# A change to a kernel

A Trainium2 kernel in Tile for eight cores. Each change is traced through the code before it is run; then its result is given, and at the end why.

## The inputs

From the reference program:

~~~python
kernel_name = 'mk_conv_preact_d1_conv_nchw384_624409'
_drawn_inputs = setup_float32
def setup_float32(seed: int = 0):
    np.random.seed(seed)
    _w = jnp.asarray
    def _rec_inputs():
        import jax
        import jax.numpy as jnp
        _gk = jax.random.key(0)
        x = -0.0001476 + 0.9999 * jax.random.normal(jax.random.fold_in(_gk, 1), (32, 384, 56, 56), jnp.float32)
        return x
    x = _rec_inputs()
    def _L0_conv_setup():
        import jax, jax.numpy as jnp
        import numpy as np
        B, C, H, W = (32, 384, 56, 56)
        key = jax.random.key(0)
        k1, k2, k3 = jax.random.split(key, 3)
        x = jax.random.normal(k1, (B, C, H, W), dtype=jnp.float32)
        weight = jax.random.normal(k2, (C, 1, H, 1), dtype=jnp.float32) * 0.02
        bias = jax.random.normal(k3, (C,), dtype=jnp.float32)
        return {'x': x, 'weight': weight, 'bias': bias}
    _L0_conv_all = _L0_conv_setup()
    _L0_conv_in = {k: v for k, v in _L0_conv_all.items() if k in ('weight', 'bias', )}
    del _L0_conv_all
    return {
        "x": x,
        "L0_conv_weight": _L0_conv_in["weight"],
        "L0_conv_bias": _L0_conv_in["bias"],
    }
def setup_float32(seed=0):
    import zlib
    import numpy as np
    out = dict(_drawn_inputs(seed))
    spreads = {}
    factors = {}
    for name, (base, spread) in spreads.items():
        noise = np.random.default_rng([zlib.crc32(name.encode()), seed]).standard_normal(out[name].shape)
        drawn = base * np.exp(spread * noise) if base else spread * noise
        out[name] = jnp.asarray(drawn.astype(out[name].dtype))
    for name, factor in factors.items():
        out[name] = (out[name] * factor).astype(out[name].dtype)
    return out
def setup_inputs():
    return {k: jnp.asarray(v).astype(jnp.bfloat16) for k, v in setup_float32(0).items()}
~~~

## The kernel

This version passes the check below.

~~~python
from concourse import mybir, bass
from concourse.libnrt import PhysicalAddress, logical_to_physical_core_id, get_dma_mask_from_physical
from concourse.masks import make_identity
NCORES = 8
B, C, H, W = 32, 384, 56, 56
F = H * W
CL = C // NCORES
GC = 12
NG = CL // GC
TPG = 3
WP = W // 2
S = 2
EPS = 1e-5
def input_shard_spec():
    ax = ("core_a", "core_b", "hbm")
    return {
        "x": (None, ax, None, None),
        "L0_conv_weight": (ax, None, None, None),
        "L0_conv_bias": (ax,),
    }
def kernel(tc, ins, outs):
    nc = tc.nc
    bf = mybir.dt.bfloat16
    f32 = mybir.dt.float32
    A = mybir.AluOpType
    AF = mybir.ActivationFunctionType
    PE, ACT, POOL, SP = (mybir.EngineType.PE, mybir.EngineType.Activation, mybir.EngineType.Pool, mybir.EngineType.SP)
    out = outs[0]
    x, wgt, bias = ins["x"], ins["L0_conv_weight"], ins["L0_conv_bias"]
    groups = [list(range(NCORES))]
    pid = nc.sync.partition_id()
    def x_rows(t, c0):
        return t[:, c0:c0 + 4].rearrange("b c h w -> c b (h w)")
    with (
        tc.sbuf_pool(name="const", bufs=1) as const,
        tc.sbuf_pool(name="xin", bufs=6) as xin,
        tc.sbuf_pool(name="work", bufs=2) as work,
        tc.sbuf_pool(name="small", bufs=4) as small,
        tc.psum_pool(name="pt", bufs=2) as ptp,
        tc.psum_pool(name="po", bufs=2) as pop,
        tc.psum_pool(name="ps", bufs=1) as psp,
        tc.tile_pool(name="dram", bufs=1, space=bass.MemoryType.DRAM) as dram,
    ):
        wd = dram.tile([CL, 2 * H], bf, name="wd")
        cblk = const.tile([2 * H, CL, 2 * H], bf, name="cblk")
        ident = const.tile([128, 128], bf, name="ident")
        sel = const.tile([128, 128], f32, name="sel")
        biasb = const.tile([128, CL // 4], bf, name="biasb")
        biasf = const.tile([128, CL // 4], f32, name="biasf")
        slots = [[const.tile([128, F], bf, name=f"slot{s}_{r}") for r in range(NCORES - 1)] for s in range(S)]
        def load_group(g):
            ts = []
            for t in range(TPG):
                xt = xin.tile([128, F], bf, name="xt")
                nc.sync.dma_start(out=xt[:], in_=x_rows(x, g * GC + 4 * t))
                ts.append(xt)
            return ts
        xts = {0: load_group(0)}
        wsrc = wgt[:, :, :, :].rearrange("c a h b -> c (a h b)")
        nc.scalar.dma_start(out=wd[:, 0:H], in_=wsrc)
        nc.scalar.dma_start(out=wd[:, H:2 * H], in_=wsrc)
        nc.gpsimd.memset(cblk[:], 0.0)
        wdap = wd[:, :]
        for w2 in range(2):
            win = bass.AP(wdap.tensor, wdap.offset + 1, [[1, H], [2 * H, CL], [1, H]])
            nc.scalar.dma_start(out=cblk[w2::2, :, w2 * H:(w2 + 1) * H], in_=win)
        for q in range(4):
            bsrc = bass.AP(bias[:].tensor, bias[:].offset + q, [[0, 32], [4, CL // 4], [1, 1]])
            nc.scalar.dma_start(out=biasb[32 * q:32 * q + 32, :].unsqueeze(2), in_=bsrc)
        nc.vector.tensor_copy(biasf[:], biasb[:])
        make_identity(nc, ident[:])
        selv = sel[:]
        nc.vector.memset(selv, 0.0)
        for d in range(-3, 4):
            nc.gpsimd.affine_select(out=selv, in_=selv, compare_op=A.not_equal, fill=1.0 / GC, base=32 * d,
                                    pattern=[[-1, 128]], channel_multiplier=1)
        for g in range(NG):
            xt3 = xts.pop(g)
            if g + 1 < NG:
                xts[g + 1] = load_group(g + 1)
            pst = psp.tile([128, 2], f32, name="pst")
            for t in range(TPG):
                bst = small.tile([128, 7, 6], f32, name="bst")
                for i in range(7):
                    nc.vector.bn_stats(out=bst[:, i, :], in_=xt3[t][:, i * 448:(i + 1) * 448])
                mv = small.tile([128, 2], f32, name="mv")
                nc.vector.bn_aggr(out=mv[:], in_=bst[:])
                nc.vector.scalar_tensor_tensor(out=mv[:, 1:2], in0=mv[:, 0:1], scalar=mv[:, 0:1], in1=mv[:, 1:2],
                                               op0=A.mult, op1=A.add)
                nc.tensor.matmul(pst[:], lhsT=sel[:], rhs=mv[:], start=(t == 0), stop=(t == TPG - 1))
            gm = small.tile([128, 2], f32, name="gm")
            nc.vector.tensor_copy(gm[:], pst[:])
            nv = small.tile([128, 1], f32, name="nv")
            nc.vector.scalar_tensor_tensor(out=nv[:], in0=gm[:, 0:1], scalar=gm[:, 0:1], in1=gm[:, 1:2],
                                           op0=A.mult, op1=A.subtract)
            va = small.tile([128, 1], f32, name="va")
            nc.vector.tensor_scalar(out=va[:], in0=nv[:], scalar1=-1.0, scalar2=0.0, op0=A.mult, op1=A.max)
            rstd = small.tile([128, 1], f32, name="rstd")
            nc.vector.tensor_scalar(out=va[:], in0=va[:], scalar1=EPS, scalar2=None, op0=A.add)
            sd = small.tile([128, 1], f32, name="sd")
            nc.scalar.activation(out=sd[:], in_=va[:], func=AF.Sqrt)
            nc.vector.reciprocal(out=rstd[:], in_=sd[:])
            for t in range(TPG):
                k = g * TPG + t
                xt = xt3[t]
                xn = work.tile([128, F], bf, name="xn")
                nc.vector.tensor_scalar(out=xn[:], in0=xt[:], scalar1=gm[:, 0:1], scalar2=rstd[:],
                                        op0=A.subtract, op1=A.mult)
                xnv = xn[:].rearrange("p (m w) -> p w m", w=WP)
                xT = work.tile([2 * H, WP, 128], bf, name="xT")
                for w0 in range(0, WP, 8):
                    nw = min(8, WP - w0)
                    pt = ptp.tile([2 * H, 8, 128], bf, name="pt")
                    for j in range(nw):
                        nc.tensor.transpose(pt[:, j, :], xnv[:, w0 + j, :], ident[:])
                    nc.scalar.copy(out=xT[:, w0:w0 + nw, :], in_=pt[:, 0:nw, :])
                ot = work.tile([128, F], bf, name="ot")
                otv = ot[:].rearrange("p (h v w) -> p h v w", v=2, w=WP)
                xv = xt[:].rearrange("p (h v w) -> p v w h", v=2, w=WP)
                for w0 in range(0, WP, 8):
                    nb = min(2, (WP - w0) // 4)
                    po = pop.tile([128, 2, 512], f32, name="po")
                    for bk in range(nb):
                        w1 = w0 + 4 * bk
                        pov = po[:, bk, 0:448].rearrange("p (v w h) -> p v w h", v=2, w=4)
                        nc.tensor.matmul(pov, lhsT=ident[:], rhs=xv[:, :, w1:w1 + 4, ::-1],
                                         start=True, stop=False, skip_group_check=True)
                        for j in range(4):
                            for q in range(4):
                                nc.tensor.matmul(pov[32 * q:32 * q + 32, :, j, :],
                                                 lhsT=xT[:, w1 + j, 32 * q:32 * q + 32],
                                                 rhs=cblk[:, 4 * k + q, :],
                                                 start=False, stop=(j == 3), skip_group_check=True,
                                                 tile_position=(0, 32 * q))
                        src = pov.rearrange("p v w h -> p h v w")[:, ::-1]
                        dst = otv[:, :, :, w1:w1 + 4]
                        if bk == 0:
                            nc.vector.tensor_scalar(out=dst, in0=src, scalar1=biasf[:, k:k + 1], scalar2=None, op0=A.add)
                        else:
                            nc.scalar.activation(out=dst, in_=src, func=AF.Identity, bias=biasf[:, k:k + 1], scale=1.0)
                sl = slots[k % S]
                with tc.collective(replica_groups=groups, shared_outs=[s[:] for s in sl], sems=1,
                                   stream=f"s{k % S}", alternate_barrier_sems=True) as cc:
                    (recv,) = cc.sems
                    for arm in tc.SwitchCoreId([POOL], n=128):
                        r = arm.logical % NCORES
                        base = arm.logical - r
                        tp = logical_to_physical_core_id(base)
                        ta = PhysicalAddress.from_phys(tp, node_id=arm.node_id_4)
                        if r:
                            cc.remote_dma(sl[r - 1][:], ot[:], remote_sem=recv, pid=ta.pnc, routing_id=ta.rid,
                                          dma_engine_mask=get_dma_mask_from_physical(arm.pa.phys, tp))
                        else:
                            cc.wait_entry_barrier(synchronizes=[])
                            n = sum(bin(get_dma_mask_from_physical(logical_to_physical_core_id(base + i), tp)).count("1")
                                    for i in range(1, NCORES))
                            cc.wait_inc(recv, n, acquire=[s[:] for s in sl])
                with tc.If(pid == 0):
                    nc.sync.dma_start(out=x_rows(out, 4 * k), in_=ot[:])
                    for r in range(1, NCORES):
                        nc.sync.dma_start(out=x_rows(out, r * CL + 4 * k), in_=sl[r - 1][:])
~~~

## The check

Each version is built for the chip and then run in the instruction-level simulator with its race detector on. The run must end, and the outputs must be finite and agree with the reference within bounds. A version can fail by a data race, a semaphore race, a deadlock, NaN or inf, wrong values, a read of memory that it has not written, or a refusal by the build. The simulator fills memory that was never written with NaN and refuses most reads of bytes that still belong to an earlier tile. Tile gives a tile its slot at its first write; tiles of one tag take their slots in the order in which the code first writes them, while other ready work may be reordered; a deadlock over slots is found when the kernel is built. The race detector takes semaphore waits and drains, with what follows from them, as order. Queue order serves between TensorE's matmuls and transposes, except in the row-tile case below; on another engine it does not order a compute instruction's write after an earlier compute instruction's read, whatever the distance. It also counts as data races, when nothing orders them, two engines on one PSUM bank and 32-partition quadrant, reads included; two matmuls from different row tiles of one tiling mode into one bank and quadrant; and two Pool instructions in which different Q7 cores both read or both write the same 16 partitions, the cores being counted from each operand's start partition. A wait on an engine's compute instruction covers its earlier compute instructions. Most reads of SBUF or PSUM bytes last written under another tensor's name are refused, padding included.

## Change 1, to the kernel above

~~~diff
--- before.py
+++ after.py
@@ -4,158 +4,255 @@
 NCORES = 8
 B, C, H, W = 32, 384, 56, 56
 F = H * W
-CL = C // NCORES
 GC = 12
-NG = CL // GC
 TPG = 3
 WP = W // 2
+FP = 128 * WP
 S = 2
 EPS = 1e-5
+CH = 392
+DVE_CH = (0, 1, 4, 5, 6)
+ACT_CH = ((2, 2), (7, 1))
+OFFS = (0, 8, 15, 22, 24)
+SENDERS = (tuple(range(1, 8)),) * 4 + ((6, 7),)
+NG = len(OFFS)
 def input_shard_spec():
-    ax = ("core_a", "core_b", "hbm")
-    return {
-        "x": (None, ax, None, None),
-        "L0_conv_weight": (ax, None, None, None),
-        "L0_conv_bias": (ax,),
-    }
+    return {}
 def kernel(tc, ins, outs):
     nc = tc.nc
     bf = mybir.dt.bfloat16
     f32 = mybir.dt.float32
     A = mybir.AluOpType
     AF = mybir.ActivationFunctionType
-    PE, ACT, POOL, SP = (mybir.EngineType.PE, mybir.EngineType.Activation, mybir.EngineType.Pool, mybir.EngineType.SP)
+    PE, ACT, DVE, POOL = (mybir.EngineType.PE, mybir.EngineType.Activation, mybir.EngineType.DVE, mybir.EngineType.Pool)
     out = outs[0]
     x, wgt, bias = ins["x"], ins["L0_conv_weight"], ins["L0_conv_bias"]
     groups = [list(range(NCORES))]
-    pid = nc.sync.partition_id()
-    def x_rows(t, c0):
-        return t[:, c0:c0 + 4].rearrange("b c h w -> c b (h w)")
+    pid = nc.sync.snap(nc.sync.partition_id(), min_val=0, max_val=NCORES - 1)
+    def rows(t, c0):
+        return t.rearrange("b c h w -> c b (h w)")
     with (
         tc.sbuf_pool(name="const", bufs=1) as const,
         tc.sbuf_pool(name="xin", bufs=6) as xin,
+        tc.sbuf_pool(name="otp", bufs=3) as otp,
         tc.sbuf_pool(name="work", bufs=2) as work,
         tc.sbuf_pool(name="small", bufs=4) as small,
-        tc.psum_pool(name="pt", bufs=2) as ptp,
-        tc.psum_pool(name="po", bufs=2) as pop,
+        tc.psum_pool(name="pt", bufs=3) as ptp,
+        tc.psum_pool(name="po", bufs=4) as pop,
         tc.psum_pool(name="ps", bufs=1) as psp,
         tc.tile_pool(name="dram", bufs=1, space=bass.MemoryType.DRAM) as dram,
     ):
-        wd = dram.tile([CL, 2 * H], bf, name="wd")
-        cblk = const.tile([2 * H, CL, 2 * H], bf, name="cblk")
+        wd = dram.tile([C, 2 * H], bf, name="wd")
+        cblks = [const.tile([2 * H, GC, 2 * H], bf, name=f"cblk{i}") for i in range(2)]
+        xns = [const.tile([128, FP], bf, name=f"xn{i}") for i in range(2)]
         ident = const.tile([128, 128], bf, name="ident")
         sel = const.tile([128, 128], f32, name="sel")
-        biasb = const.tile([128, CL // 4], bf, name="biasb")
-        biasf = const.tile([128, CL // 4], f32, name="biasf")
+        selb = const.tile([128, 128], f32, name="selb")
+        selq = const.tile([4, 128], bf, name="selq")
+        epst = const.tile([128, 1], f32, name="epst")
+        junk = const.tile([128, 2 * CH], bf, name="junk")
+        biasq = const.tile([4, NG * TPG], bf, name="biasq")
+        biasf = const.tile([128, NG * TPG], f32, name="biasf")
         slots = [[const.tile([128, F], bf, name=f"slot{s}_{r}") for r in range(NCORES - 1)] for s in range(S)]
-        def load_group(g):
-            ts = []
-            for t in range(TPG):
-                xt = xin.tile([128, F], bf, name="xt")
-                nc.sync.dma_start(out=xt[:], in_=x_rows(x, g * GC + 4 * t))
-                ts.append(xt)
-            return ts
-        xts = {0: load_group(0)}
+        xts = {}
+        def load_tile(g, t, parts=1):
+            xt = xin.tile([128, F], bf, name="xt")
+            src = x[:, bass.ds(pid * GC + (OFFS[g] * GC + 4 * t), 4)].rearrange("b c h w -> c b (h w)")
+            n = F // parts
+            for i in range(parts):
+                nc.sync.dma_start(out=xt[:, i * n:(i + 1) * n], in_=src[:, :, i * n:(i + 1) * n])
+            xts[g * TPG + t] = xt
+        def load_par(g):
+            cb = cblks[g % 2]
+            v = wd[bass.ds(pid * GC + OFFS[g] * GC, GC), 1:1 + H]
+            for w2 in range(2):
+                win = bass.AP(v.tensor, v.offset, [[1, H], [2 * H, GC], [1, H]])
+                nc.sync.dma_start(out=cb[w2::2, :, w2 * H:(w2 + 1) * H], in_=win)
+            bsrc = bias[bass.ds(pid * GC + OFFS[g] * GC, GC)].rearrange("(t q) -> q t", q=4).unsqueeze(2)
+            nc.sync.dma_start(out=biasq[:, g * TPG:(g + 1) * TPG].unsqueeze(2), in_=bsrc)
+        for t in range(TPG):
+            load_tile(0, t, parts=2)
         wsrc = wgt[:, :, :, :].rearrange("c a h b -> c (a h b)")
         nc.scalar.dma_start(out=wd[:, 0:H], in_=wsrc)
         nc.scalar.dma_start(out=wd[:, H:2 * H], in_=wsrc)
-        nc.gpsimd.memset(cblk[:], 0.0)
-        wdap = wd[:, :]
-        for w2 in range(2):
-            win = bass.AP(wdap.tensor, wdap.offset + 1, [[1, H], [2 * H, CL], [1, H]])
-            nc.scalar.dma_start(out=cblk[w2::2, :, w2 * H:(w2 + 1) * H], in_=win)
-        for q in range(4):
-            bsrc = bass.AP(bias[:].tensor, bias[:].offset + q, [[0, 32], [4, CL // 4], [1, 1]])
-            nc.scalar.dma_start(out=biasb[32 * q:32 * q + 32, :].unsqueeze(2), in_=bsrc)
-        nc.vector.tensor_copy(biasf[:], biasb[:])
+        for cb in cblks:
+            nc.vector.memset(cb[:], 0.0)
+        for xn in xns:
+            nc.vector.memset(xn[:, F:], 0.0)
+        nc.vector.memset(epst[:], EPS)
+        nc.vector.memset(sel[:], 0.0)
+        nc.vector.memset(selq[:], 1.0)
         make_identity(nc, ident[:])
-        selv = sel[:]
-        nc.vector.memset(selv, 0.0)
         for d in range(-3, 4):
-            nc.gpsimd.affine_select(out=selv, in_=selv, compare_op=A.not_equal, fill=1.0 / GC, base=32 * d,
-                                    pattern=[[-1, 128]], channel_multiplier=1)
-        for g in range(NG):
-            xt3 = xts.pop(g)
-            if g + 1 < NG:
-                xts[g + 1] = load_group(g + 1)
-            pst = psp.tile([128, 2], f32, name="pst")
-            for t in range(TPG):
-                bst = small.tile([128, 7, 6], f32, name="bst")
-                for i in range(7):
-                    nc.vector.bn_stats(out=bst[:, i, :], in_=xt3[t][:, i * 448:(i + 1) * 448])
-                mv = small.tile([128, 2], f32, name="mv")
-                nc.vector.bn_aggr(out=mv[:], in_=bst[:])
-                nc.vector.scalar_tensor_tensor(out=mv[:, 1:2], in0=mv[:, 0:1], scalar=mv[:, 0:1], in1=mv[:, 1:2],
-                                               op0=A.mult, op1=A.add)
-                nc.tensor.matmul(pst[:], lhsT=sel[:], rhs=mv[:], start=(t == 0), stop=(t == TPG - 1))
+            nc.gpsimd.affine_select(out=sel[:], in_=sel[:], compare_op=A.not_equal, fill=len(DVE_CH) * CH / (F * GC),
+                                    base=32 * d, pattern=[[-1, 128]], channel_multiplier=1)
+        nc.gpsimd.affine_select(out=selq[:], in_=selq[:], compare_op=A.is_ge, fill=0.0, base=0,
+                                pattern=[[1, 128]], channel_multiplier=-32)
+        nc.gpsimd.affine_select(out=selq[:], in_=selq[:], compare_op=A.is_ge, fill=0.0, base=31,
+                                pattern=[[-1, 128]], channel_multiplier=32)
+        nc.gpsimd.tensor_scalar(out=selb[:], in0=sel[:], scalar1=1.0 / (len(DVE_CH) * CH), scalar2=None, op0=A.mult)
+        load_par(0)
+        for t in range(TPG):
+            load_tile(1, t)
+        load_par(1)
+        stats = {}
+        norm = {}
+        xTs = {}
+        def stat(g, t):
+            xt = xts[g * TPG + t]
+            bst = small.tile([128, len(DVE_CH), 6], f32, name="bst")
+            for i, c in enumerate(DVE_CH):
+                nc.vector.bn_stats(out=bst[:, i, :], in_=xt[:, c * CH:(c + 1) * CH])
+            acc = small.tile([128, 4], f32, name="acc")
+            for i, (c, n) in enumerate(ACT_CH):
+                src = xt[:, c * CH:(c + n) * CH]
+                nc.scalar.activation(out=junk[:, 0:n * CH], in_=src, func=AF.Identity, accum_out=acc[:, 2 * i:2 * i + 1])
+                nc.scalar.activation(out=junk[:, 0:n * CH], in_=src, func=AF.Square,
+                                     accum_out=acc[:, 2 * i + 1:2 * i + 2])
+            mv = small.tile([128, 2], f32, name="mv")
+            nc.vector.bn_aggr(out=mv[:], in_=bst[:])
+            nc.vector.scalar_tensor_tensor(out=mv[:, 1:2], in0=mv[:, 0:1], scalar=mv[:, 0:1], in1=mv[:, 1:2],
+                                           op0=A.mult, op1=A.add)
+            stats.setdefault(g, []).append((mv, acc))
+        def fin(g):
+            pst = psp.tile([128, 512], f32, name="pst")
+            st = stats.pop(g)
+            for t, (mv, acc) in enumerate(st):
+                nc.tensor.matmul(pst[:, 0:2], lhsT=selb[:], rhs=acc[:, 0:2], start=(t == 0), stop=False)
+                nc.tensor.matmul(pst[:, 0:2], lhsT=selb[:], rhs=acc[:, 2:4], start=False, stop=False)
+                nc.tensor.matmul(pst[:, 0:2], lhsT=sel[:], rhs=mv[:], start=False, stop=(t == TPG - 1))
             gm = small.tile([128, 2], f32, name="gm")
-            nc.vector.tensor_copy(gm[:], pst[:])
+            nc.vector.tensor_copy(gm[:], pst[:, 0:2])
             nv = small.tile([128, 1], f32, name="nv")
             nc.vector.scalar_tensor_tensor(out=nv[:], in0=gm[:, 0:1], scalar=gm[:, 0:1], in1=gm[:, 1:2],
                                            op0=A.mult, op1=A.subtract)
             va = small.tile([128, 1], f32, name="va")
             nc.vector.tensor_scalar(out=va[:], in0=nv[:], scalar1=-1.0, scalar2=0.0, op0=A.mult, op1=A.max)
+            sd = small.tile([128, 1], f32, name="sd")
+            nc.scalar.activation(out=sd[:], in_=va[:], func=AF.Sqrt, bias=epst[:])
             rstd = small.tile([128, 1], f32, name="rstd")
-            nc.vector.tensor_scalar(out=va[:], in0=va[:], scalar1=EPS, scalar2=None, op0=A.add)
-            sd = small.tile([128, 1], f32, name="sd")
-            nc.scalar.activation(out=sd[:], in_=va[:], func=AF.Sqrt)
             nc.vector.reciprocal(out=rstd[:], in_=sd[:])
-            for t in range(TPG):
-                k = g * TPG + t
-                xt = xt3[t]
-                xn = work.tile([128, F], bf, name="xn")
-                nc.vector.tensor_scalar(out=xn[:], in0=xt[:], scalar1=gm[:, 0:1], scalar2=rstd[:],
-                                        op0=A.subtract, op1=A.mult)
-                xnv = xn[:].rearrange("p (m w) -> p w m", w=WP)
-                xT = work.tile([2 * H, WP, 128], bf, name="xT")
-                for w0 in range(0, WP, 8):
-                    nw = min(8, WP - w0)
-                    pt = ptp.tile([2 * H, 8, 128], bf, name="pt")
-                    for j in range(nw):
-                        nc.tensor.transpose(pt[:, j, :], xnv[:, w0 + j, :], ident[:])
-                    nc.scalar.copy(out=xT[:, w0:w0 + nw, :], in_=pt[:, 0:nw, :])
-                ot = work.tile([128, F], bf, name="ot")
-                otv = ot[:].rearrange("p (h v w) -> p h v w", v=2, w=WP)
-                xv = xt[:].rearrange("p (h v w) -> p v w h", v=2, w=WP)
-                for w0 in range(0, WP, 8):
-                    nb = min(2, (WP - w0) // 4)
-                    po = pop.tile([128, 2, 512], f32, name="po")
-                    for bk in range(nb):
-                        w1 = w0 + 4 * bk
-                        pov = po[:, bk, 0:448].rearrange("p (v w h) -> p v w h", v=2, w=4)
-                        nc.tensor.matmul(pov, lhsT=ident[:], rhs=xv[:, :, w1:w1 + 4, ::-1],
-                                         start=True, stop=False, skip_group_check=True)
-                        for j in range(4):
-                            for q in range(4):
-                                nc.tensor.matmul(pov[32 * q:32 * q + 32, :, j, :],
-                                                 lhsT=xT[:, w1 + j, 32 * q:32 * q + 32],
-                                                 rhs=cblk[:, 4 * k + q, :],
-                                                 start=False, stop=(j == 3), skip_group_check=True,
-                                                 tile_position=(0, 32 * q))
-                        src = pov.rearrange("p v w h -> p h v w")[:, ::-1]
-                        dst = otv[:, :, :, w1:w1 + 4]
-                        if bk == 0:
-                            nc.vector.tensor_scalar(out=dst, in0=src, scalar1=biasf[:, k:k + 1], scalar2=None, op0=A.add)
-                        else:
-                            nc.scalar.activation(out=dst, in_=src, func=AF.Identity, bias=biasf[:, k:k + 1], scale=1.0)
-                sl = slots[k % S]
-                with tc.collective(replica_groups=groups, shared_outs=[s[:] for s in sl], sems=1,
-                                   stream=f"s{k % S}", alternate_barrier_sems=True) as cc:
+            norm[g] = (gm, rstd)
+        def finbias(g):
+            pb = psp.tile([128, 512], f32, name="pst")
+            nc.tensor.matmul(pb[:, 0:TPG], lhsT=selq[:], rhs=biasq[:, g * TPG:(g + 1) * TPG], start=True, stop=True)
+            nc.scalar.copy(out=biasf[:, g * TPG:(g + 1) * TPG], in_=pb[:, 0:TPG])
+        def normalize(k):
+            gm, rstd = norm[k // TPG]
+            xt, xn = xts[k], xns[k % 2]
+            parts = ((0, 8), (8, 28)) if k == 0 else ((0, 28),)
+            for a, b in parts:
+                nc.vector.tensor_scalar(out=xn[:, 0:F].rearrange("p (m w) -> p m w", w=WP)[:, :, a:b],
+                                        in0=xt[:].rearrange("p (m w) -> p m w", w=WP)[:, :, a:b],
+                                        scalar1=gm[:, 0:1], scalar2=rstd[:], op0=A.subtract, op1=A.mult)
+        def transposes(k):
+            xnv = xns[k % 2][:].rearrange("p (m w) -> p w m", w=WP)
+            xT = work.tile([2 * H, WP, 128], bf, name="xT")
+            for i, w0 in enumerate(range(0, WP, 8)):
+                nw = min(8, WP - w0)
+                pt = ptp.tile([128, 8, 128], bf, name="pt")
+                for j in range(nw):
+                    nc.tensor.transpose(pt[:, j, :], xnv[:, w0 + j, :], ident[:])
+                if k == 0 and i % 2 == 1:
+                    nc.vector.tensor_copy(out=xT[:, w0:w0 + nw, :], in_=pt[0:2 * H, 0:nw, :])
+                else:
+                    nc.scalar.copy(out=xT[:, w0:w0 + nw, :], in_=pt[0:2 * H, 0:nw, :])
+            xTs[k] = xT
+        def conv(k):
+            g, t = divmod(k, TPG)
+            xt, xT, cb = xts.pop(k), xTs.pop(k), cblks[g % 2]
+            ot = otp.tile([128, F], bf, name="ot")
+            otv = ot[:].rearrange("p (h v w) -> p h v w", v=2, w=WP)
+            xv = xt[:].rearrange("p (h v w) -> p v w h", v=2, w=WP)
+            xh = xt[:].rearrange("p (h v w) -> p h v w", v=2, w=WP)
+            bcol = biasf[:, k:k + 1]
+            for i, w1 in enumerate(range(0, WP, 4)):
+                on_act = i in (2, 5)
+                po = pop.tile([128, 512], f32, name="po")
+                pov = po[:, 0:448].rearrange("p (v w h) -> p v w h", v=2, w=4)
+                if on_act:
+                    nc.tensor.matmul(pov, lhsT=ident[:], rhs=xv[:, :, w1:w1 + 4, ::-1],
+                                     start=True, stop=False, skip_group_check=True)
+                for j in range(4):
+                    for q in range(4):
+                        nc.tensor.matmul(pov[32 * q:32 * q + 32, :, j, :],
+                                         lhsT=xT[:, w1 + j, 32 * q:32 * q + 32],
+                                         rhs=cb[:, 4 * t + q, :],
+                                         start=not on_act, stop=True, skip_group_check=True,
+                                         tile_position=(0, 32 * q))
+                src = pov.rearrange("p v w h -> p h v w")[:, ::-1]
+                dst = otv[:, :, :, w1:w1 + 4]
+                if on_act:
+                    nc.scalar.activation(out=dst, in_=src, func=AF.Identity, bias=bcol, scale=1.0)
+                else:
+                    nc.vector.scalar_tensor_tensor(out=dst, in0=src, scalar=bcol, in1=xh[:, :, :, w1:w1 + 4],
+                                                   op0=A.add, op1=A.add)
+            return ot
+        def send(k, ot):
+            g, t = divmod(k, TPG)
+            sl = slots[k % S]
+            snd = SENDERS[g]
+            if g * TPG + t < 6:
+                with tc.If(pid == 0):
+                    nc.sync.dma_start(out=out[:, OFFS[g] * GC + 4 * t:OFFS[g] * GC + 4 * t + 4]
+                                      .rearrange("b c h w -> c b (h w)"), in_=ot[:])
+            np_ = 4 if k == 0 else 2
+            n = 128 // np_
+            for p in range(np_):
+                pr = slice(p * n, (p + 1) * n)
+                dsts = [sl[r - 1][pr] for r in snd]
+                with tc.collective(replica_groups=groups, shared_outs=dsts, sems=1,
+                                   stream=f"q{p}" if k == 0 else f"s{k % S}_{p}", alternate_barrier_sems=True) as cc:
                     (recv,) = cc.sems
                     for arm in tc.SwitchCoreId([POOL], n=128):
                         r = arm.logical % NCORES
                         base = arm.logical - r
                         tp = logical_to_physical_core_id(base)
                         ta = PhysicalAddress.from_phys(tp, node_id=arm.node_id_4)
-                        if r:
-                            cc.remote_dma(sl[r - 1][:], ot[:], remote_sem=recv, pid=ta.pnc, routing_id=ta.rid,
+                        if r in snd:
+                            cc.remote_dma(sl[r - 1][pr], ot[pr], remote_sem=recv, pid=ta.pnc, routing_id=ta.rid,
                                           dma_engine_mask=get_dma_mask_from_physical(arm.pa.phys, tp))
+                        elif r == 0:
+                            cc.wait_entry_barrier(synchronizes=[])
+                            tot = sum(bin(get_dma_mask_from_physical(logical_to_physical_core_id(base + i), tp)).count("1")
+                                      for i in snd)
+                            cc.wait_inc(recv, tot, acquire=dsts)
                         else:
                             cc.wait_entry_barrier(synchronizes=[])
-                            n = sum(bin(get_dma_mask_from_physical(logical_to_physical_core_id(base + i), tp)).count("1")
-                                    for i in range(1, NCORES))
-                            cc.wait_inc(recv, n, acquire=[s[:] for s in sl])
                 with tc.If(pid == 0):
-                    nc.sync.dma_start(out=x_rows(out, 4 * k), in_=ot[:])
-                    for r in range(1, NCORES):
-                        nc.sync.dma_start(out=x_rows(out, r * CL + 4 * k), in_=sl[r - 1][:])
+                    for r in snd:
+                        c0 = (r + OFFS[g]) * GC + 4 * t + p * n // 32
+                        nc.sync.dma_start(out=out[:, c0:c0 + n // 32].rearrange("b c h w -> c b (h w)"), in_=sl[r - 1][pr])
+        NK = NG * TPG
+        with tc.manual_schedule(engines={PE, ACT, DVE}):
+            for t in range(TPG):
+                stat(0, t)
+            fin(0)
+            finbias(0)
+            normalize(0)
+            transposes(0)
+            normalize(1)
+            for k in range(NK):
+                g, t = divmod(k, TPG)
+                if k > 0 and k + 1 < NK:
+                    transposes(k + 1)
+                ot = conv(k)
+                if k == 0:
+                    transposes(1)
+                send(k, ot)
+                if g + 1 < NG:
+                    if t == 0:
+                        stat(g + 1, 0)
+                    elif t == 1:
+                        stat(g + 1, 1)
+                        stat(g + 1, 2)
+                        fin(g + 1)
+                        finbias(g + 1)
+                if k + 2 < NK:
+                    normalize(k + 2)
+                if g + 2 < NG:
+                    cond = (pid > 0) if g + 2 < 4 else (pid > 5)
+                    with tc.If(cond):
+                        load_tile(g + 2, t)
+                        if t == 2:
+                            load_par(g + 2)
~~~

### Trace

1. Hunks in order.
 - Constants: `CL` goes; `FP = 3584`, `CH = 392`, `OFFS`, `SENDERS` and `NG = 5` arrive.
 - Sharding: `input_shard_spec` returns `{}`, so each core sees whole inputs and indexes by `pid`.
 - Pools: `otp` 3, `pt` 3, `po` 4, `ps` 1.
 - Tiles: two `cblks`, two `xns`, and `selb`, `selq`, `epst`, `junk`, `biasq`, `biasf`.
 - Loads: `load_tile` and `load_par` use `pid` offsets.
 - Statistics: split between `bn_stats` and two ACT sums per chunk.
 - Convolution: one `po` bank per four columns; the residual is added on VectorE for most.
 - Sends: pieces of 32 or 64 partitions; core 0 stores.
 - Main loop: loads for groups 2 to 4 sit inside `tc.If(cond)`.

2. Do the groups cover all channels? There are 384/12 = 32 groups. Core `pid` takes `pid + OFFS[g]`. g=0 gives 0..7 and g=1 gives 8..15, core 0 storing 0 and 8 itself because `g * TPG + t < 6`. g=2 from cores 1..7 gives 16..22, g=3 gives 23..29, g=4 from cores 6 and 7 gives 30 and 31. Every channel is stored once. Core 0's groups 2 to 4, and cores 1..5's group 4, are never sent.

3. Space. In bytes per partition: slots 14 × 6272 = 87808, xin 37632, otp 18816, xT 14336, xns 14336, cblks 5376, the rest a few KiB. That is near 182 KB, against about 208 KiB usable by the Trainium skill's SBUF page. PSUM: `pt` is 8·128·2 = 2048 bytes, one bank each, so 3 + 4 + 1 = 8 banks. It fits exactly.

4. Statistics scale. `DVE_CH` covers 5 chunks, 1960 elements; `ACT_CH` covers chunks 2, 3 and 7. Together eight chunks of 392 make 3136. `sel` holds 1960/(3136·12), and `selb` divides that by 1960, giving 1/37632. Mean times the first plus raw sums times the second is the group mean. All four columns of `acc` are written (0..3). No error in scale.

5. Padding for the transposes. `xnv` views 3584 elements as 128 by 28; the transpose reads m up to 127. `nc.vector.memset(xn[:, F:], 0.0)` writes 3136..3583 under the same tile, and `normalize` writes 0..3135. For k=0 it does so as two column parts, 0..8 and 8..28. Every byte has a writer, and only rows `0:2 * H` of `pt` are copied out.

6. PSUM flags in `conv`. For VectorE columns every matmul has `start=True`. That clears bits of the bank in that quadrant but not data, by the PSUM page of the Trainium skill; each matmul writes its own `j` columns and none accumulates, so earlier columns survive. Over 4 j and 4 q all 448 columns are written. On ACT columns i=2 and 5 the identity matmul starts and the others add. The row position is 0 throughout, so no two row tiles meet.

7. Weights and bias. `wd` gets both halves by DMA; the window from offset 1 reaches column 1 + 55 + 55 = 111, inside 112. `selq` keeps column p for row q where 0 ≤ p − 32q ≤ 31, so one matmul spreads `biasq` rows over four quadrants. `finbias(g)` reads `biasq[:, g * TPG:(g + 1) * TPG]`.

8. Slot reuse in `xin`. Tiles 0..5 fill six slots before the loop. At k=0, after `conv(0)`, `load_tile(2, 0)` makes tile 6, which takes the slot of tile 0. `conv(0)` is the last reader of that tile, ahead in the code, so the slot wait closes and no cycle appears. `load_par(2)` at k=2 follows `conv(2)`, the last reader of `cblks[0]` in group 0.

9. Who writes tile 6 on core 0? The load is
 `cond = (pid > 0) if g + 2 < 4 else (pid > 5)`
 `with tc.If(cond): load_tile(g + 2, t)`.
 For g=0, cond is `pid > 0`; core 0 skips it. Is there another writer of tile 6? The only writes to `xt` are in `load_tile`. Is the reader conditional as well? At k=3, g=1, t=0, `stat(g + 1, 0)` runs `stat(2, 0)` with no `If` and no core test; it reads `xt[:, c * CH:(c + 1) * CH]` with `bn_stats` and with ACT. On core 0 those bytes were last written under tile 0. The check refuses most reads of bytes that still belong to an earlier tile.

10. Does the same hold for bias? `load_par(2)` at k=2 sits under the same `If`. `biasq` has 15 columns and no memset; core 0 writes columns 0..5 only. At k=4 `finbias(2)` reads columns 6..8, never written on core 0. On cores 1 to 5 group 4 repeats both faults: columns 12..14 and tiles 12..14 have `pid > 5`. `cblks` is milder: it keeps group 0's weights under its own name, so core 0 there reads old but written bytes.

11. Could the idle results be harmless? They are never sent by `SENDERS`, and core 0 stores its own `ot` only for k < 6, so final output would not carry them. The reads still execute, and a refusal of the read does not depend on whether the value is used.

12. Sends. For k=0 four streams `q0..q3`, afterwards `s{k % 2}_{p}`. Core 0 waits for the sum over `snd`, and non-senders wait only at the entry barrier. In group 4 the sum counts cores 6 and 7, the same two that send. For p pieces, `c0 = (r + OFFS[g]) * GC + 4 * t + p * n // 32`, with n=64 advancing by 2 channels and n=32 by 1. Counts and destinations agree.

13. Weighing. Steps 9 and 10 hold on every schedule on core 0; the earliest in program order is `stat(2, 0)` on tile 6, a stale slot, followed by the unwritten `biasq` columns. The unwritten read from step 10 would come later than the stale read. No race or cycle was found ahead of it. The forecast is a refused read of memory that still holds another tile's data.

Verdict before the run: it reads memory that it has not written, or goes out of bounds (chance of passing: 7 in 100).

### Result

The version read memory that it had not written, or went out of bounds.

~~~text
concourse.bass_interp.WorkerFailure: Worker process crashed during simulation: 1 (exit code 1)
Worker 1 raised RuntimeError: Attempt to read data for sbuf tensor xt_1126 (id: 58) accessed memory that's potentially conflicting with
- xt_149 (line 59, id: 32)
~~~

## Trying a fix

Step 9 found this: `xt_1126` is likely tile 6, read by `stat(2, 0)` where `tc.If(cond)` skipped its load, while the slot still belongs to `xt_149`, likely tile 0. The worker number need not be a core number. Making the loads unconditional also mends step 10's `biasq`.

~~~diff
--- before.py
+++ after.py
@@ -252,7 +252,5 @@
                     normalize(k + 2)
                 if g + 2 < NG:
-                    cond = (pid > 0) if g + 2 < 4 else (pid > 5)
-                    with tc.If(cond):
-                        load_tile(g + 2, t)
-                        if t == 2:
-                            load_par(g + 2)
+                    load_tile(g + 2, t)
+                    if t == 2:
+                        load_par(g + 2)
~~~

Every core now writes each `xt` tile and each `biasq` column before reading it. The largest channel is 7·12 + 24·12 + 11 = 383, in bounds; idle cores compute duplicate groups that `SENDERS` never sends. No tile is added. The loads may now be reordered among the stores, still behind their slot waits. A hidden fault in the split collectives is the main remaining risk. Chance of passing: 77 in 100.

The patched version passed the check.

The run bears out the diagnosis: filling every tile ends the refused read. Since one edit moved `load_tile` and `load_par` together, it does not show that `biasq` alone would have failed. The patched version was not run on a chip. It cures the fault but gives up the per-core skip: core 0 loads nine more tiles, cores 1 to 5 three each. Putting the readers of idle groups under the same condition was not tried.

## Why change 1 failed

A skipped load does not skip the new tile. `xin.tile` still hands the readers a fresh `xt` whose slot holds an older one's bytes. The rule, that most reads of bytes last written under another tensor's name are refused, comes from the check. In the first kernel `load_group(g + 1)` had no `If`, so every core filled what it read. By the code the idle results are discarded (chip: not run).

The trace in hindsight. The forecast before the first run was right. Step 9 decided it, by setting the conditional `load_tile` against the unconditional `stat(2, 0)`. The coverage (0 to 31), the slot bytes (87808), the eight PSUM banks, the 1/37632 scale and the weight window all recount. Step 1 is loose in one point: ScalarE takes two sums per entry of `ACT_CH`, so chunks 2 and 3 share one pair. Step 13 ranks by program order on core 0. The second fault, `biasq` columns never written, was real by the code though the message does not reach it. The patched version loads those columns on every core, and new weights into `cblks` with them, so the old weights of step 10 are gone too.

To carry over. When a change puts a tile's load under a per-core `If`, check that every reader of that tile runs only on cores that run the load, or that the bytes were written under that tile's name on the cores that skip it.
